# A change to a kernel

A Trainium2 kernel in raw Bass. Each change is traced through the code before it is run; then its result is given, and at the end why.

## The inputs

The reference program's inputs, by name, type and shape:

~~~text
x: float32 [32, 64, 128]
ctx_1024: float32 [32, 1601, 128]
mask_BxS2_bk0: bool [32, 1601]
L0_xattn_ln_x_g: float32 [128]
L0_xattn_ln_x_b: float32 [128]
L0_xattn_ln_l_g: float32 [128]
L0_xattn_ln_l_b: float32 [128]
L0_xattn_Wq: float32 [128, 1024]
L0_xattn_Wkv: float32 [128, 2048]
L0_xattn_Wout: float32 [1024, 128]
L0_xattn_ln_o_g: float32 [128]
L0_xattn_ln_o_b: float32 [128]
L0_attn_Wq: float32 [128, 128]
L0_attn_bq: float32 [128]
L0_attn_Wk: float32 [128, 128]
L0_attn_bk: float32 [128]
L0_attn_Wv: float32 [128, 128]
L0_attn_bv: float32 [128]
L0_attn_Wo: float32 [128, 128]
L0_attn_bo: float32 [128]
L0_attn_slopes: float32 [16]
L0_ffn_clip_x: float32 [1]
L0_ffn_clip_down: float32 [1]
L0_ffn_w_gate: float32 [352, 128]
L0_ffn_w_up: float32 [352, 128]
L0_ffn_w_down: float32 [128, 352]
~~~

## The kernel

This version passes the check below. Parts that the changes do not touch are left out, as marked.

~~~python
from contextlib import ExitStack
import numpy as np
import concourse.bass as bass
from concourse import mybir
F32 = mybir.dt.float32
F16 = mybir.dt.float16
BF16 = mybir.dt.bfloat16
U8 = mybir.dt.uint8
I32 = mybir.dt.int32
ALU = mybir.AluOpType
ACT = mybir.ActivationFunctionType
AX = mybir.AxisListType
B, M, N, D, H, E = 32, 64, 1601, 128, 16, 64
HQ = H * M
PAIRS = B // 2
P = 128
HALF = HQ // 2
LAG = 2
RING = 4
SRING = 2
EPS = 1e-5
AH, AE = 16, 8
FF = 352
FC = [(0, 128), (128, 128), (256, 96)]
TOK = B * M
# ... lines 26 to 29 left out
class Plan:
    def __init__(self, first, at):
# ... lines 32 to 34 left out
        self.CH = self.FULL + 1
        self.TILES = self.CH + 1
# ... lines 37 to 42 left out
        self.STEPS = len(self.steps)
        self.GROUPS = -(-self.CH // 4)
        self.PARTS = self.KEYS // 512 + 1
        self.JOB_T, self.JOB_Q = 0, self.GROUPS
        self.JOB_MAX = self.JOB_Q + 4
# ... lines 48 to 54 stand in the diff
    def chunk(self, tile):
        return self.CH - 1 if tile == 1 else tile - 2
    def jobs_at(self, t):
        steps = self.at["T"] + self.at["Q"] + self.at["MAX"] + [self.at["MT"]]
# ... lines 59 to 76 stand in the diff
    es = ExitStack()
    with es:
        sb = lambda name, shape, dt: es.enter_context(nc.sbuf_tensor(name, shape, dt))
        def happened(value):
            return not isinstance(value, int) or value > 0
# ... lines 82 to 127 left out
        s_kexp_ready = es.enter_context(nc.semaphore("kexp_ready"))
        s_lat_loaded = [es.enter_context(nc.semaphore(f"lat_loaded{k}")) for k in range(2)]
        s_lat_moments = es.enter_context(nc.semaphore("lat_moments"))
        s_lat_rstd = es.enter_context(nc.semaphore("lat_rstd"))
        s_lat_stored = es.enter_context(nc.semaphore("lat_stored"))
        s_lat_ve = es.enter_context(nc.semaphore("lat_ve"))
        s_lhat_ready = es.enter_context(nc.semaphore("lhat_ready"))
        s_lnT_ready = es.enter_context(nc.semaphore("lnT_ready"))
        s_lt_ready = es.enter_context(nc.semaphore("lt_ready"))
        s_mask32_ready = es.enter_context(nc.semaphore("mask32_ready"))
        s_mask_col = es.enter_context(nc.semaphore("mask_col"))
        s_maskbias_ready = es.enter_context(nc.semaphore("maskbias_ready"))
# ... lines 140 to 145 left out
        s_rstd_a = es.enter_context(nc.semaphore("rstd_a"))
        s_rstd_b = es.enter_context(nc.semaphore("rstd_b"))
# ... lines 148 to 156 stand in the diff
        s_raw_zero = es.enter_context(nc.semaphore("raw_zero"))
        s_rden_ready = es.enter_context(nc.semaphore("rden_ready"))
# ... lines 159 to 161 left out
        s_attn_b = es.enter_context(nc.semaphore("attn_b"))
        s_self_scores = es.enter_context(nc.semaphore("self_scores"))
# ... lines 164 to 180 left out
        s_values_done = es.enter_context(nc.semaphore("values_done"))
        s_vblk_ready = es.enter_context(nc.semaphore("vblk_ready"))
        s_x1_ready = es.enter_context(nc.semaphore("x1_ready"))
        s_x2_ready = es.enter_context(nc.semaphore("x2_ready"))
# ... lines 185 to 187 left out
        s_xhat_ready = es.enter_context(nc.semaphore("xhat_ready"))
        s_xmax_row = es.enter_context(nc.semaphore("xmax_row"))
        s_xmax_one = es.enter_context(nc.semaphore("xmax_one"))
# ... lines 191 to 208 stand in the diff
        qkc_l = sb("qkc_l", [P, 2, HQ], F16)
        qkl_h = sb("qkl_h", [P, HQ], F16)
        qkl_l = sb("qkl_l", [P, HQ], F16)
        mrow = sb("mrow", [1, HQ], F16)
        mT = sb("mT", [8, P], F16)
        mx = sb("mx", [P, 8, 4], F32)
# ... lines 215 to 225 stand in the diff
        rstd = sb("rstd", [P, WHOLE.CH], F32)
        a_h = sb("a_h", [P, 2, H, D], F16)
        a_l = sb("a_l", [P, 2, H, D], F16)
# ... lines 229 to 235 left out
        def words(at, *shape):
            n = int(np.prod(shape))
            v = arena[:, at:at + n]
            if len(shape) == 2:
                v = v.rearrange("p (a b) -> p a b", a=shape[0])
            if len(shape) == 3:
                v = v.rearrange("p (a b c) -> p a b c", a=shape[0], b=shape[1])
            return v
# ... lines 244 to 247 left out
        lat = words(11264, PAIRS, D)
        lt_hi = words(13312, 1024).bitcast(F16).rearrange("p (a b) -> p a b", a=PAIRS)
        lt_lo = words(8704, 1024).bitcast(F16).rearrange("p (a b) -> p a b", a=PAIRS)
# ... lines 251 to 256 left out
        diag = words(11872, D)
        lnT_all = x2_all[:, :, :].rearrange("p a b -> p (a b)").bitcast(F16).rearrange("p (a b) -> p a b", a=2)
        ltT_all = xf_all[:, :, :].rearrange("p a b -> p (a b)").bitcast(F16).rearrange("p (a b) -> p a b", a=2)
        z_c = [words(0, 2, HQ), words(2048, 2, HQ)]
# ... lines 261 to 267 stand in the diff
        xq32 = words(6144, 2048)
        hq = words(8192, 3072).bitcast(BF16).rearrange("p (a b) -> p a b", a=3)
        xq = words(11264, 1024).bitcast(BF16).rearrange("p (a b) -> p a b", a=PAIRS)
        xqT = words(12288, 1024).bitcast(BF16)
# ... lines 272 to 282 left out
        rows = {k: sb(f"row_{k}", [P, D], F32) for k in ("go", "bo", "abo", "abv")}
        cols = {k: sb(f"col_{k}", [P, 1], F32) for k in ("gx", "bx", "gl", "bl", "bq", "bk")}
        slope_row = sb("slope_row", [P, AH], F32)
        clip_row = sb("clip_row", [P, 2], F32)
# ... lines 287 to 292 stand in the diff
        early = sb("early", [P, 2], F32)
        early_flag = sb("early_flag", [P, 1], I32)
# ... lines 295 to 316 left out
        qT = sb("qT", [P, D], F32)
        kT = sb("kT", [P, D], F32)
# ... lines 319 to 327 left out
        bank = [es.enter_context(nc.psum_tensor(f"bank{k}", [P, 512], F32)) for k in range(8)]
        ubank, sbank, jbank, abank = bank[0:2], bank[2:4], bank[4:6], bank[6:8]
        SETUP = ([("wq", 0), ("wq", 1), ("early", 0)] + [("wk", k) for k in range(4)] + [("A", k) for k in range(8)]
# ... lines 331 to 345 left out
            cl, hg = divmod(k, 4)
            return t[:, cl, 8 * (hg // 2) + hg % 2:8 * (hg // 2) + 8:2, :]
# ... lines 348 to 360 stand in the diff
            for back in range(2):
                if since > back:
                    tail(plan, i - 1 - back, (j + 1 + back) % 2, s + back * 2 * plan.STEPS)
        def drain_pairs(plan, tail):
            for s in range(4 * plan.STEPS):
                if s < 2 * plan.STEPS:
                    tail(plan, PAIRS - 1, 1, s)
                    tail(plan, PAIRS - 2, 0, s + 2 * plan.STEPS)
                else:
                    tail(plan, PAIRS - 1, 1, s)
        block = es.enter_context(nc.Block())
        @block.sync
        def _(sp):
            def load_ctx(plan, b, par):
                mid = plan.FIRST + plan.FULL * P
                sp.dma_start(raw[:, par, 0:plan.FULL, :], ctx[bass.ds(b, 1), plan.FIRST:mid, :].rearrange("o (p c) d -> (o p) c d", c=plan.FULL)).then_inc(s_ctx_loaded[par], 16)
                for half in range(2 if plan.PAIRED else 1):
                    sp.dma_start(raw[M * half:M * half + plan.TAIL, par, plan.FULL, :], ctx[bass.ds(b, 1), mid:N, :].rearrange("o p d -> (o p) d")).then_inc(s_ctx_loaded[par], 16)
            def load_queries(n):
                sp.dma_start(lnT[:, :, :], lnT_dram[:, :, bass.ds(n * M, M)].rearrange("s d q -> d s q")).then_inc(s_lnT_loaded, 16)
            def load_latents(n, par):
# ... lines 382 to 388 stand in the diff
                sp.wait_ge(s_jobs_taken, n * plan.JOBS + plan.JOBS)
                sp.dma_start(mrow[0:1, :], mT[:, :]).then_inc(s_shift_loaded, 16)
# ... lines 391 to 398 left out
            def rden_rows(b, par, pair):
# ... lines 400 to 405 left out
                for odd in range(2):
                    sp.dma_start(rdenb[E * odd:E * odd + E, :, M * par:M * par + M], row[odd].partition_broadcast(E)).then_inc(s_den_loaded, 16)
            def load_x(p):
                if happened(p):
                    sp.wait_ge(s_x1_ready, p)
                sp.dma_start(xpair[:, :], x[bass.ds(p * 2, 2), :, :].rearrange("b q d -> (b q) d")).then_inc(s_x_loaded, 16)
            sp.dma_start(lat, x.rearrange("(a b) q d -> (b q) a d", b=2)).then_inc(s_in_lat, 16)
# ... lines 413 to 415 left out
            for k, w in (("go", lno_g), ("bo", lno_b), ("abo", a_bo), ("abv", a_bv)):
                sp.dma_start(rows[k][:, :], w.partition_broadcast(P)).then_inc(s_in_rows, 16)
# ... lines 418 to 422 left out
            def attention(plan):
# ... lines 424 to 432 stand in the diff
                sp.dma_start(lnT_dram.rearrange("s d q -> d s q"), lnT_all).then_inc(s_lat_stored, 16)
# ... lines 434 to 440 stand in the diff
                sp.wait_ge(s_jobs_made, plan.JOB_Q + 4)
# ... lines 442 to 451 left out
                def body(i, j, since, last):
                    for k in range(2):
                        b, par = i * 2 + k, k
# ... lines 455 to 461 stand in the diff
                        if not last:
                            sp.wait_ge(s_values_done, b * plan.STEPS + plan.LAT)
# ... lines 464 to 494 left out
        def _(pool):
# ... lines 496 to 499 left out
            g.memset(ident[:, :], 0.0).then_inc(s_pool_c, 1)
            g.memset(ones[:, :], 1.0)
            g.memset(bmask_tmp[:, :], 1.0)
            g.memset(nhalf[:, :], -0.5).then_inc(s_pool_c, 1)
            pool.wait_ge(s_pool_c, 2)
            g.affine_select(out=ident[:, :], in_=ident[:, :], pattern=[[-1, P]], compare_op=ALU.not_equal,
                            fill=1.0, base=0, channel_multiplier=1).then_inc(s_ident, 1)
            g.affine_select(out=blockmask[:, :], in_=bmask_tmp[:, :], pattern=[[-AE, AH]], compare_op=ALU.is_ge,
                            fill=0.0, base=0, channel_multiplier=1).then_inc(s_pool_c, 1)
# ... lines 509 to 521 stand in the diff
                g.memset(mask_bias[plan][:, :, :], 0.0)
            g.memset(hmax[:, :], 0.0).then_inc(s_consts, 1)
            pool.wait_ge(s_consts, 1)
            for r in range(2):
                pool.wait_ge(s_lat_moments, r + 1)
                g.tensor_tensor(sve[:, :], smv[:, :, 1], epsrow[:, :], ALU.add).then_inc(s_lat_ve, 1)
                pool.wait_ge(s_lat_ve, r + 1)
                g.tensor_tensor(srs[:, :], sve[:, :], nhalf[:, :], ALU.pow).then_inc(s_lat_rstd, 1)
            masked, count = setup_done("mask", WHOLE)
            pool.wait_ge(masked, count)
            def ahead(plan, n, par, t):
                at, CH = plan.at, plan.CH
                if t == at["RSTD"]:
                    pool.wait_ge(s_ctx_moments, n + 1)
                    g.tensor_tensor(ve[:, 0:CH], mv[:, 0:CH, 1], epsrow[:, 0:CH], ALU.add).then_inc(s_ctx_ve, 1)
                    pool.wait_ge(s_ctx_ve, n + 1)
                    g.tensor_tensor(rstd[:, 0:CH], ve[:, 0:CH], nhalf[:, 0:CH], ALU.pow).then_inc(s_ctx_rstd, 1)
                if t == at["MASK"]:
                    pool.wait_ge(s_xhat_ready, n + 1)
# ... lines 541 to 560 stand in the diff
                    r = (at["P0"], at["P1"]).index(s)
                    pool.wait_ge(s_moments_a, p * 2 + r + 1)
# ... lines 563 to 575 stand in the diff
                if s == at["P2"]:
                    pool.wait_ge(s_moments_b, p + 1)
                    g.tensor_tensor(sve[:, 2:3], smv[:, 2:3, 1], epsrow[:, 0:1], ALU.add).then_inc(s_ve_b, 1)
                    pool.wait_ge(s_ve_b, p + 1)
                    g.tensor_tensor(srs[:, 2:3], sve[:, 2:3], nhalf[:, 0:1], ALU.pow).then_inc(s_rstd_b, 1)
            def attention(plan):
                for t in range(plan.STEPS):
                    ahead(plan, 0, 0, t)
                for t in range(plan.STEPS):
                    prep(plan, 0, 0, t)
                    ahead(plan, 1, 1, t)
# ... lines 587 to 593 stand in the diff
                            ahead(plan, i * 2 + k + 2, k, t)
                        background(plan, i, j, since, s, tail)
# ... lines 596 to 602 left out
                drain_pairs(plan, tail)
# ... lines 604 to 609 left out
        def _(act):
# ... lines 611 to 641 left out
            def prep(plan, n, par, t):
                for j in plan.jobs_at(t):
                    bk = jbank[j % 2]
                    if j < plan.JOB_Q:
                        m, width = j - plan.JOB_T, min(4, plan.CH - 4 * (j - plan.JOB_T)) * P
                        act.wait_ge(s_jobs_made, n * plan.JOBS + j + 1)
                        a.activation(xtT_h[:, par, 512 * m:512 * m + width], bk[:, 0:width], ACT.Copy).then_inc(s_xtT_hi, 1)
                    elif j < plan.JOB_MAX:
                        q = j - plan.JOB_Q
                        act.wait_ge(s_jobs_made, n * plan.JOBS + j + 1)
                        hf, cl = divmod(q, 2)
                        col = slice(HALF * hf, HALF * hf + HALF)
                        if q == 1 and happened(n):
                            act.wait_ge(s_scores_ready, (n - 1) * plan.STEPS + plan.LAT)
                        if cl == 0:
                            a.activation(qkc_h[:, par, col], bk[:, :], ACT.Identity, bias=ident[:, 127:128]).then_inc(s_qk_hi, 1)
                        else:
                            a.activation(qkl_h[:, col], bk[:, :], ACT.Copy).then_inc(s_qk_hi, 1)
            def probs(plan, i, k, t):
# ... lines 661 to 679 stand in the diff
            def copy_latents_part(plan, b, pair, k, j, h):
                act.wait_ge(s_values_done, b * plan.STEPS + min(h + 1, plan.LAT))
                if k == 0 and h == 0 and happened(pair - 1):
                    act.wait_ge(s_attn_a, (pair - 2) * 3 + 1)
                a.activation(z_l[j][:, k, HALF * h:HALF * h + HALF], ubank[h][:, :], ACT.Copy).then_inc(s_ul_copied, 1)
            def tail(plan, p, j, s):
                at = plan.at
                if s == at["XHT_OUT"]:
                    act.wait_ge(s_attn_a, p * 3 + 2)
                    a.activation(xhT[:, :], abank[0][:, 0:P], ACT.Copy).then_inc(s_xhT_ready, 1)
                if s == at["QKV_OUT"]:
                    act.wait_ge(s_attn_a, p * 3 + 3)
                    if happened(p):
                        act.wait_ge(s_self_scores, 2 * p)
                    a.activation(qT[:, :], abank[0][:, 0:P], ACT.Identity, bias=cols["bq"][:, :])
                    a.activation(kT[:, :], abank[0][:, P:2 * P], ACT.Identity, bias=cols["bk"][:, :]).then_inc(s_qk_ready, 1)
                if s == at["EXP"]:
                    act.wait_ge(s_tsc_shifted, p + 1)
                    flat = tsc[:, :, :].rearrange("p h k -> p (h k)")
                    a.activation(flat, flat, ACT.Exp).then_inc(s_sprobs_ready, 1)
                if s in at["PT_OUT"]:
                    m = at["PT_OUT"].index(s)
                    act.wait_ge(s_attn_b, p * 7 + 3 + m)
                    a.activation(pT[:, 4 * m:4 * m + 4, :].rearrange("p h q -> p (h q)"), abank[1][:, :], ACT.Copy).then_inc(s_pT_ready, 1)
                if s == at["CXT_OUT"]:
                    act.wait_ge(s_attn_b, p * 7 + 6)
                    a.activation(cxT[:, :], abank[1][:, 0:P], ACT.Copy).then_inc(s_cxT_ready, 1)
            def attention(plan):
# ... lines 708 to 710 left out
                def body(i, j, since, last):
                    for s in range(2 * plan.STEPS):
                        k, t = divmod(s, plan.STEPS)
                        b = i * 2 + k
                        more = not (last and k == 1)
# ... lines 716 to 722 stand in the diff
                            copy_context_part(plan, b - 1, i - 1 + k, 1 - k, (j + 1 + k) % 2, t - LAG + 2)
# ... lines 724 to 739 left out
                drain_pairs(plan, tail)
# ... lines 741 to 764 left out
        def _(pe):
            mm = nc.tensor.matmul
# ... lines 767 to 769 left out
            for q, (kind, k) in enumerate(SETUP):
                bk = setup_bank(kind, k)
                if q >= 8:
                    emptied, count = setup_done(*SETUP[q - 8])
# ... lines 774 to 806 left out
                if kind == "A":
                    cl, hg = divmod(k, 4)
                    formed, count = setup_done("wk", 3)
                    pe.wait_ge(formed, count)
                    for c in range(4):
                        h = head_of(hg, c)
                        rws = slice(E * (h % 2), E * (h % 2) + E)
# ... lines 814 to 840 left out
            def job(plan, n, par, j):
# ... lines 842 to 850 left out
                elif j < plan.JOB_MAX:
                    if j == plan.JOB_Q:
                        pe.wait_ge(s_lnT_loaded, 16 * n + 16)
                    hf, cl = divmod(j - plan.JOB_Q, 2)
# ... lines 855 to 859 left out
                elif j < plan.JOB_MT:
# ... lines 861 to 868 left out
                    else:
                        rest = plan.KEYS - 512 * part
# ... lines 871 to 879 left out
            def scores(plan, i, k, t):
# ... lines 881 to 889 left out
                parts = [(bk[r * hf:r * hf + r, :] if half is None else bk[0:r, :], slice(HALF * hf, HALF * hf + HALF))
# ... lines 891 to 902 left out
                if tile == 0:
                    for dst, col in parts:
                        op = mm(dst, onesrow[0:1, 0:r], mrow[0:1, col], start=False, stop=True)
                op.then_inc(s_scores_ready, 1)
# ... lines 907 to 931 stand in the diff
                    q = at["ST1"].index(s)
# ... lines 933 to 939 stand in the diff
                        for cl, z in enumerate((z_c, z_l)):
                            for odd in range(2):
                                col = slice((2 * c + odd) * E, (2 * c + odd) * E + E)
# ... lines 943 to 952 left out
                if s == at["XHT"]:
                    pe.wait_ge(s_xh_ready, p + 1)
                    nc.tensor.transpose(abank[0][:, 0:P], xh[:, :], ident[:, :]).then_inc(s_attn_a, 1)
                if s == at["QKV"]:
                    pe.wait_ge(s_xhT_ready, p + 1)
                    mm(abank[0][:, 0:P], awT[:, 0, :], xhT[:, :], start=True, stop=True)
                    mm(abank[0][:, P:2 * P], awT[:, 1, :], xhT[:, :], start=True, stop=True)
                    for k in range(2):
# ... lines 961 to 977 stand in the diff
                    if m == 1:
# ... lines 979 to 982 left out
                    op.then_inc(s_attn_b, 1)
                if s == at["PV"]:
                    pe.wait_ge(s_pT_ready, 2 * p + 2)
                    pe.wait_ge(s_vblk_ready, p + 1)
# ... lines 987 to 989 left out
                    op.then_inc(s_attn_b, 1)
                if s == at["CXT"]:
                    pe.wait_ge(s_cx_ready, p + 1)
                    nc.tensor.transpose(abank[1][:, 0:P], cx[:, :], ident[:, :]).then_inc(s_attn_b, 1)
                if s == at["WO"]:
                    pe.wait_ge(s_cxT_ready, p + 1)
                    mm(abank[1][:, 0:P], cxT[:, :], awT[:, 3, :], start=True, stop=True).then_inc(s_attn_b, 1)
            def attention(plan):
# ... lines 998 to 1000 left out
                def body(i, j, since, last):
                    for s in range(2 * plan.STEPS):
                        k, t = divmod(s, plan.STEPS)
                        b = i * 2 + k
                        more = not (last and k == 1)
# ... lines 1006 to 1011 stand in the diff
                            values(plan, b - 1, 1 - k, t - LAG + plan.STEPS)
# ... lines 1013 to 1022 left out
                body(PAIRS - 2, 0, 2, False)
# ... lines 1024 to 1030 stand in the diff
                attention(WINDOW)
            with pe.Else():
                attention(WHOLE)
# ... lines 1034 to 1037 left out
            mm(bank[0][:, P:P + 1], ones[0:1, :], fst[0:1, 1:2], start=True, stop=True).then_inc(s_xmax_ready, 1)
# ... lines 1039 to 1043 left out
            pe.wait_ge(s_x2_ready, PAIRS)
# ... lines 1045 to 1067 left out
        def _(dve):
# ... lines 1069 to 1121 left out
            for kind, k in SETUP:
# ... lines 1123 to 1131 left out
                if kind == "mask":
                    dve.wait_ge(s_setup_made, setup_made(kind, k))
                    view = lambda r, c0, c1: bk[0:r, c0 * B:c1 * B].rearrange("p (c b) -> p b c", b=B)
                    tail = P if k.PAIRED else k.TAIL
# ... lines 1136 to 1183 left out
            def ahead(plan, n, par, t):
                at, CH = plan.at, plan.CH
# ... lines 1186 to 1202 left out
            def prep(plan, n, par, t):
                at, CH, JOBS = plan.at, plan.CH, plan.JOBS
                for j in plan.jobs_at(t):
# ... lines 1206 to 1211 left out
                    elif j < plan.JOB_MAX:
                        q = j - plan.JOB_Q
                        dve.wait_ge(s_qk_hi, 4 * n + q + 1)
                        hf, cl = divmod(q, 2)
                        col = slice(HALF * hf, HALF * hf + HALF)
                        if cl == 0:
                            v.scalar_tensor_tensor(qkc_l[:, par, col], bk[:, :], ident[:, 127:128], qkc_h[:, par, col], ALU.add, ALU.subtract).then_inc(s_jobs_taken, 1)
                        else:
                            v.tensor_tensor(qkl_l[:, col], bk[:, :], qkl_h[:, col], ALU.subtract).then_inc(s_jobs_taken, 1)
# ... lines 1221 to 1226 left out
                            v.tensor_reduce(negm[:, :], mx[:, :, 0:plan.PARTS], AX.X, ALU.max, negate=True).then_inc(s_negm_ready, 1)
                    else:
# ... lines 1229 to 1246 stand in the diff
                    if happened(b):
                        dve.wait_ge(s_den_stored, 16 * b)
                    v.tensor_tensor(rcol[:, :], dcol[:, 0, :], dcol[:, 1, :], ALU.add).then_inc(s_dsum_ready, 1)
# ... lines 1250 to 1257 left out
            def tail(plan, p, j, s):
# ... lines 1259 to 1268 left out
                if s == at["X1"]:
# ... lines 1270 to 1277 left out
                    v.tensor_tensor(x1[:, :], t1[:, :], xpair[:, :], ALU.add).then_inc(s_x1_ready, 1)
# ... lines 1279 to 1284 left out
                if s == at["VBLK"]:
                    v.tensor_tensor(x1b[:, :], x1[:, :], rows["abo"][:, :], ALU.add)
                    dve.wait_ge(s_qk_ready, p + 1)
                    for half in range(2):
                        rws = slice(64 * half, 64 * half + 64)
                        for k in range(2):
                            src = abank[0][rws, (2 + k) * P:(3 + k) * P].rearrange("p (a b e) -> p a b e", b=2, e=AE)[:, :, half, :]
                            bias = rows["abv"][rws, :].rearrange("p (a b e) -> p a b e", b=2, e=AE)[:, :, half, :]
                            op = v.tensor_tensor(vblk[rws, k, :, 9 * half:9 * half + AE], src, bias, ALU.add)
                    op.then_inc(s_vblk_ready, 1)
# ... lines 1295 to 1301 stand in the diff
                        v.tensor_reduce(smax[:, :], tsc[:, :, :], AX.X, ALU.max).then_inc(s_smax_ready, 1)
                if s == at["CX"]:
                    dve.wait_ge(s_attn_b, p * 7 + 5)
                    src = abank[1][:, 0:8 * 18].rearrange("p (a b e) -> p a b e", b=2, e=AE + 1)
                    v.reciprocal(sden[:, :, :].unsqueeze(3), src[:, :, :, AE:AE + 1]).then_inc(s_sden_ready, 1)
                    dve.wait_ge(s_sden_ready, p + 1)
                    v.tensor_tensor(cx[:, :].rearrange("p (a b e) -> p a b e", b=2, e=AE), src[:, :, :, 0:AE],
                                    sden[:, :, :].unsqueeze(3).to_broadcast([P, 8, 2, AE]), ALU.mult).then_inc(s_cx_ready, 1)
                if s == at["X2"]:
                    dve.wait_ge(s_attn_b, p * 7 + 7)
                    v.tensor_tensor(x2[:, :], abank[1][:, 0:D], x1b[:, :], ALU.add).then_inc(s_x2_ready, 1)
                    dve.wait_ge(s_x2_ready, p + 1)
                    moments(x2[:, :], 2).then_inc(s_moments_b, 1)
                if s == at["XF"]:
# ... lines 1316 to 1320 left out
                    v.tensor_reduce(amax[:, bass.ds(p, 1)], xf, AX.X, ALU.max, apply_absolute_value=True).then_inc(s_pair_done, 1)
            def attention(plan):
# ... lines 1323 to 1328 left out
                def body(i, j, since, last):
                    for s in range(2 * plan.STEPS):
                        k, t = divmod(s, plan.STEPS)
                        b = i * 2 + k
# ... lines 1333 to 1339 stand in the diff
                            ahead(plan, b + 2, k, t)
                        if k == 1:
# ... lines 1342 to 1422 left out
~~~

## The check

Each version is built for the chip and then run in the instruction-level simulator with its race detector on. The run must end, and the outputs must be finite and agree with the reference within bounds. A version can fail by a data race, a semaphore race, a deadlock, NaN or inf, wrong values, a read of memory that it has not written, or a refusal by the build. The simulator fills memory that was never written with NaN and refuses most reads of bytes that still belong to an earlier tile. The race detector takes semaphore waits and drains, with what follows from them, as order. Queue order serves between TensorE's matmuls and transposes, except in the row-tile case below; on another engine it does not order a compute instruction's write after an earlier compute instruction's read, whatever the distance. It also counts as data races, when nothing orders them, two engines on one PSUM bank and 32-partition quadrant, reads included; two matmuls from different row tiles of one tiling mode into one bank and quadrant; and two Pool instructions in which different Q7 cores both read or both write the same 16 partitions, the cores being counted from each operand's start partition. A wait on an engine's compute instruction covers its earlier compute instructions. Most reads of SBUF or PSUM bytes last written under another tensor's name are refused, padding included.

## Change 1, to the kernel above

~~~diff
--- before.py
+++ after.py
@@ -48,7 +48,6 @@
         self.JOB_MT = self.JOB_MAX + 8 * self.PARTS
         self.JOBS = self.JOB_MT + 1
         self.at = at
-        self.POOL_LO = [t for t in range(self.STEPS) if t not in at["DVE_LO"]]
     def rows(self, t):
         tile, half = self.steps[t]
         return P if half is None or tile > 1 else (M, self.TAIL)[tile]
@@ -59,18 +58,18 @@
         return [j for j, step in enumerate(steps) if step == t]
 WHOLE = Plan(0, dict(
     STATS={14: (0, 5), 15: (5, 9), 16: (9, 13)}, AGGR=17, RSTD=18, XHAT=20, MASK=21,
-    T=[0.5, 1.5, 2.5, 3.5], Q=[4.5, 5.5, 6.5, 7.5], XT=8, XLO={9: (0, 3), 10: (3, 6), 11: (6, 9), 12: (9, 11), 13: (11, 13)},
+    T=[0.5, 1.5, 2.5, 3.5], Q=[4.5, 5.5, 6.5, 7.5], XV={8: (0, 3), 9: (3, 6), 10: (6, 9), 11: (9, 11), 12: (11, 13)},
     MAX=[11 + m // 3 + 0.5 * (m % 3 > 0) for m in range(32)], MT=23,
-    DVE_LO=[4, 5, 6, 7], RDEN=8,
+    RDEN=8,
     ST1=[10, 11, 14, 15], YN=[13, 17], ST2=17, M0=19, P0=19, X1=21, M1=22, P1=23, XH=24, XHT=25, XHT_OUT=26, QKV=27, QKV_OUT=28,
-    VBLK=29, KEXP=[30, 31], SC=[34, 36], ALIBI=[35, 37], SHIFT=38, EXP=40, PT=[41, 43], PT_OUT=[42, 44],
+    VBLK=29, KEXP=30, SC=34, ALIBI=[35, 37], SHIFT=38, EXP=40, PT=[41, 43], PT_OUT=[42, 44],
     PV=45, CX=47, CXT=48, CXT_OUT=49, WO=50, X2=51, P2=51, XF=53))
 WINDOW = Plan(N - 448, dict(
     STATS={1: (0, 4)}, AGGR=1, RSTD=2, XHAT=6, MASK=6,
-    T=[0], Q=[0, 1, 1, 1.5], XT=2, XLO={3: (0, 4)}, MAX=[2, 2.5, 3, 3.5, 4, 4.5, 4.5, 5], MT=5.5,
-    DVE_LO=[], RDEN=3,
+    T=[0], Q=[0, 1, 1, 1.5], XV={2: (0, 4)}, MAX=[2, 2.5, 3, 3.5, 4, 4.5, 4.5, 5], MT=5.5,
+    RDEN=3,
     ST1=[3, 4, 7, 8], YN=[6, 9], ST2=9, M0=10, P0=10, X1=11, M1=11, P1=12, XH=13, XHT=14, XHT_OUT=14, QKV=15, QKV_OUT=15,
-    VBLK=16, KEXP=[16, 17], SC=[18, 21], ALIBI=[18, 22], SHIFT=22, EXP=23, PT=[24, 25], PT_OUT=[24, 25],
+    VBLK=16, KEXP=16, SC=18, ALIBI=[18, 19], SHIFT=20, EXP=22, PT=[24, 25], PT_OUT=[24, 25],
     PV=26, CX=27, CXT=28, CXT_OUT=28, WO=29, X2=30, P2=30, XF=31))
 def program(nc, x, ctx, mask, lnx_g, lnx_b, lnl_g, lnl_b, wq, wkv, wout, lno_g, lno_b,
             a_wq, a_bq, a_wk, a_bk, a_wv, a_bv, a_wo, a_bo, slopes, clip_x, clip_d, w_gate, w_up, w_down, out):
@@ -148,9 +147,6 @@
         s_ve_a = es.enter_context(nc.semaphore("ve_a"))
         s_ve_b = es.enter_context(nc.semaphore("ve_b"))
         s_pool_c = es.enter_context(nc.semaphore("pool_c"))
-        s_probs_hi_ready = es.enter_context(nc.semaphore("probs_hi_ready"))
-        s_probs_lo_dve = es.enter_context(nc.semaphore("probs_lo_dve"))
-        s_probs_lo_pool = es.enter_context(nc.semaphore("probs_lo_pool"))
         s_probs_ready = es.enter_context(nc.semaphore("probs_ready"))
         s_qk_hi = es.enter_context(nc.semaphore("qk_hi"))
         s_qk_ready = es.enter_context(nc.semaphore("qk_ready"))
@@ -191,18 +187,16 @@
         s_xmax_ready = es.enter_context(nc.semaphore("xmax_ready"))
         s_xqT_ready = es.enter_context(nc.semaphore("xqT_ready"))
         s_xq_ready = es.enter_context(nc.semaphore("xq_ready"))
-        s_xt_hi_ready = es.enter_context(nc.semaphore("xt_hi_ready"))
         s_xtT_hi = es.enter_context(nc.semaphore("xtT_hi"))
-        s_xt_lo_ready = es.enter_context(nc.semaphore("xt_lo_ready"))
+        s_xv_ready = es.enter_context(nc.semaphore("xv_ready"))
         s_y_ready = es.enter_context(nc.semaphore("y_ready"))
         s_ctx_loaded = [es.enter_context(nc.semaphore(f"ctx_loaded{k}")) for k in range(2)]
         lnT_dram = nc.dram_tensor("lnT_dram", [2, D, TOK], F16).ap()
         ltT_dram = nc.dram_tensor("ltT_dram", [2, D, TOK], F16).ap()
-        lt_dram = nc.dram_tensor("lt_dram", [TOK, 2, D], F16).ap()
+        lt_dram = nc.dram_tensor("lt_dram", [TOK, D], F32).ap()
         den_dram = nc.dram_tensor("den_dram", [2, HQ], F32).ap()
         raw = sb("raw", [P, 2, WHOLE.CH, D], F32)
-        xt_h = sb("xt_h", [P, 2, WHOLE.CH, D], F16)
-        xt_l = sb("xt_l", [P, 2, WHOLE.CH, D], F16)
+        xv = sb("xv", [P, 2, WHOLE.CH, D], F32)
         xtT_h = sb("xtT_h", [P, 2, WHOLE.CH * P], F16)
         xtT_l = sb("xtT_l", [P, 2, WHOLE.CH * P], F16)
         qkc_h = sb("qkc_h", [P, 2, HQ], F16)
@@ -215,11 +209,9 @@
         negm = sb("negm", [P, 8], F32)
         maskbias = sb("maskbias", [P, 2, WHOLE.CH], F32)
         p32 = sb("p32", [P, RING, HALF], F32)
-        p_h = sb("p_h", [P, RING, HALF], F16)
-        p_l = sb("p_l", [P, RING, HALF], F16)
         lnT = sb("lnT", [P, 2, M], F16)
         ltT = sb("ltT", [P, 2, 2, M], F16)
-        lt = sb("lt", [P, 2, 2, D], F16)
+        lt = sb("lt", [P, 2, D], F32)
         st = sb("st", [P, WHOLE.CH, 6], F32)
         mv = sb("mv", [P, WHOLE.CH, 2], F32)
         ve = sb("ve", [P, WHOLE.CH], F32)
@@ -261,7 +253,7 @@
         z_l = [words(4096, 2, HQ), words(6144, 2, HQ)]
         rdenb = words(8192, 8, 2 * M)
         y_n = words(9216, 8, 2 * M)
-        kexp = words(10240, 2, AH, M)
+        kexp = words(10240, 2, AH // 2, M)
         tsc = words(12288, AH, M)
         pT = words(13312, 8, P)
         hT = words(0, 3, TOK)
@@ -287,6 +279,7 @@
         dist = sb("dist", [P, M], F32)
         alibi = sb("alibi", [P, AH, M], F32)
         blockmask = sb("blockmask", [P, AH], F32)
+        halfmask = sb("halfmask", [P, AH // 2], F32)
         bmask_tmp = sb("bmask_tmp", [P, AH], F32)
         mask_row = {p: sb(f"mask_row_{p.KEYS}", [P, B, p.CH], F32) for p in (WHOLE, WINDOW)}
         mask_bias = {p: sb(f"mask_bias_{p.KEYS}", [P, B, p.CH], F32) for p in (WHOLE, WINDOW)}
@@ -348,13 +341,6 @@
         by_head = lambda bk: bk[:, :].rearrange("p (h d) -> p h d", h=4)
         SETUP_ACT = sum(LAST[j] == "act" for j, _ in SETUP)
         SETUP_DVE = sum(LAST[j] == "dve" for j, _ in SETUP)
-        def rest_done(plan, b, t, back):
-            t -= back
-            if t < 0:
-                b, t = b - 1, t + plan.STEPS
-            if t in plan.at["DVE_LO"]:
-                return s_probs_lo_dve, b * len(plan.at["DVE_LO"]) + plan.at["DVE_LO"].index(t) + 1
-            return s_probs_lo_pool, b * len(plan.POOL_LO) + plan.POOL_LO.index(t) + 1
         def slot_of(plan, k, t):
             return (k * plan.STEPS + t) % RING
         def background(plan, i, j, since, s, tail):
@@ -382,7 +368,7 @@
                 cols_of = bass.ds(n * M, M)
                 sp.dma_start(ltT[:, par, :, :], ltT_dram[:, :, cols_of].rearrange("s d q -> d s q")).then_inc(s_lat_loaded[par], 16)
                 for half in range(2):
-                    sp.dma_start(lt[M * half:M * half + M, par, :, :], lt_dram[cols_of, :, :]).then_inc(s_lat_loaded[par], 16)
+                    sp.dma_start(lt[M * half:M * half + M, par, 0:127], lt_dram[cols_of, 0:127]).then_inc(s_lat_loaded[par], 16)
             def load_rows(plan, n, par):
                 sp.wait_ge(s_jobs_made, n * plan.JOBS + plan.JOB_MT)
                 sp.dma_start(xtT_h[127:128, par, 0:plan.CH * P], onesrow[:, 0:plan.CH * P]).then_inc(s_shift_loaded, 16)
@@ -424,9 +410,8 @@
                 sp.wait_ge(s_raw_zero, 1)
                 load_ctx(plan, 0, 0)
                 load_ctx(plan, 1, 1)
-                sp.wait_ge(s_lt_ready, 2)
-                sp.dma_start(lt_dram[:, 0, :].rearrange("(a p) d -> p a d", p=P), lt_hi).then_inc(s_lat_stored, 16)
-                sp.dma_start(lt_dram[:, 1, :].rearrange("(a p) d -> p a d", p=P), lt_lo).then_inc(s_lat_stored, 16)
+                sp.wait_ge(s_lhat_ready, 2)
+                sp.dma_start(lt_dram[:, 0:127].rearrange("(a p) d -> p a d", p=P), lat[:, :, 0:127]).then_inc(s_lat_stored, 16)
                 sp.wait_ge(s_lnT_ready, 2)
                 sp.dma_start(lnT[:, :, :], lnT_all[:, :, 0:M]).then_inc(s_lnT_loaded, 16)
                 sp.wait_ge(s_lnT_ready, 8)
@@ -434,7 +419,7 @@
                 stored, count = setup_done("ltT", 3)
                 sp.wait_ge(stored, count)
                 sp.dma_start(ltT_dram.rearrange("s d q -> d s q"), ltT_all).then_inc(s_lat_stored, 16)
-                sp.wait_ge(s_lat_stored, 64)
+                sp.wait_ge(s_lat_stored, 48)
                 load_latents(0, 0)
                 load_latents(1, 1)
                 sp.wait_ge(s_consts, 1)
@@ -455,7 +440,7 @@
                         pair, side = (i, j) if k == 1 else (i - 1, 1 - j)
                         more = not (last and k == 1)
                         if not last:
-                            sp.wait_ge(s_xt_lo_ready, b + 1)
+                            sp.wait_ge(s_xv_ready, b + 1)
                             load_ctx(plan, b + 2, par)
                         if since or k == 1:
                             den_rows(b - 1, 1 - par, side)
@@ -509,13 +494,15 @@
             pool.wait_ge(s_pool_c, 3)
             g.affine_select(out=blockmask[:, :], in_=blockmask[:, :], pattern=[[AE, AH]], compare_op=ALU.is_ge,
                             fill=0.0, base=AE - 1, channel_multiplier=-1).then_inc(s_pool_c, 1)
+            pool.wait_ge(s_pool_c, 4)
+            g.tensor_tensor(halfmask[:, :], blockmask[:, 0:8], blockmask[:, 8:16], ALU.add)
             g.iota(dist[:, :], pattern=[[1, M]], base=0, channel_multiplier=-1, allow_small_or_imprecise_dtypes=True)
             g.memset(zrow[:, :], 0.0)
             g.memset(epsrow[:, :], EPS)
             g.memset(magic[:, :], MAGIC)
             g.memset(onesrow[:, :], 1.0)
-            g.memset(xt_l[:, :, :, 127:128], 0.0)
-            g.memset(xt_h[:, :, :, 127:128], 1.0)
+            g.memset(xv[:, :, :, 127:128], 1.0)
+            g.memset(lt[:, :, 127:128], 1.0)
             g.memset(vblk[:, :, :, :], 0.0).then_inc(s_pool_c, 1)
             for plan in (WHOLE, WINDOW):
                 g.memset(mask_row[plan][:, :, :], 0.0)
@@ -541,20 +528,16 @@
                     g.tensor_copy(raw[:, par, 0:CH, 127:128], mask_row[plan][:, bass.ds(n, 1), :].rearrange("p o c -> p c o")).then_inc(s_mask_col, 1)
             def prep(plan, n, par, t):
                 at, CH = plan.at, plan.CH
-                if t == at["XT"]:
-                    g.tensor_copy(maskbias[:, par, 0:CH], mask_bias[plan][:, bass.ds(n, 1), :].rearrange("p o c -> p (o c)")).then_inc(s_maskbias_ready, 1)
-                if t in at["XLO"]:
-                    c0, c1 = at["XLO"][t]
-                    pool.wait_ge(s_xt_hi_ready, n + 1)
-                    op = g.tensor_tensor(xt_l[:, par, c0:c1, 0:127], raw[:, par, c0:c1, 0:127], xt_h[:, par, c0:c1, 0:127], ALU.subtract)
+                if t in at["XV"]:
+                    c0, c1 = at["XV"][t]
+                    if c0 == 0:
+                        pool.wait_ge(s_xhat_ready, n + 1)
+                        if happened((n - 1) * plan.STEPS):
+                            pool.wait_ge(s_values_done, (n - 1) * plan.STEPS)
+                        g.tensor_copy(maskbias[:, par, 0:CH], mask_bias[plan][:, bass.ds(n, 1), :].rearrange("p o c -> p (o c)")).then_inc(s_maskbias_ready, 1)
+                    op = g.tensor_copy(xv[:, par, c0:c1, 0:127], raw[:, par, c0:c1, 0:127])
                     if c1 == CH:
-                        op.then_inc(s_xt_lo_ready, 1)
-            def rest(plan, i, k, t):
-                if t in plan.at["DVE_LO"]:
-                    return
-                gg, r, slot = (i * 2 + k) * plan.STEPS + t, plan.rows(t), slot_of(plan, k, t)
-                pool.wait_ge(s_probs_hi_ready, gg + 1)
-                g.tensor_tensor(p_l[0:r, slot, :], p32[0:r, slot, :], p_h[0:r, slot, :], ALU.subtract).then_inc(s_probs_lo_pool, 1)
+                        op.then_inc(s_xv_ready, 1)
             def tail(plan, p, j, s):
                 at = plan.at
                 if s in (at["P0"], at["P1"]):
@@ -563,13 +546,12 @@
                     g.tensor_tensor(sve[:, r:r + 1], smv[:, r:r + 1, 1], epsrow[:, 0:1], ALU.add).then_inc(s_ve_a, 1)
                     pool.wait_ge(s_ve_a, p * 2 + r + 1)
                     g.tensor_tensor(srs[:, r:r + 1], sve[:, r:r + 1], nhalf[:, 0:1], ALU.pow).then_inc(s_rstd_a, 1)
-                if s in at["KEXP"]:
-                    k = at["KEXP"].index(s)
+                if s == at["KEXP"]:
                     pool.wait_ge(s_qk_ready, p + 1)
                     if happened(2 * p):
                         pool.wait_ge(s_self_scores, 2 * p)
-                    g.tensor_tensor(kexp[:, k, :, :], kT[:, k * M:k * M + M].unsqueeze(1).to_broadcast([P, AH, M]),
-                                    blockmask[:, :].unsqueeze(2).to_broadcast([P, AH, M]), ALU.mult).then_inc(s_kexp_ready, 1)
+                    g.tensor_tensor(kexp, kT[:, :].rearrange("p (k m) -> p k m", k=2).unsqueeze(2).to_broadcast([P, 2, AH // 2, M]),
+                                    halfmask[:, :].unsqueeze(1).unsqueeze(3).to_broadcast([P, 2, AH // 2, M]), ALU.mult).then_inc(s_kexp_ready, 1)
                 if s == at["SHIFT"]:
                     pool.wait_ge(s_smax_ready, p + 1)
                     g.tensor_tensor(tsc[:, :, :], tsc[:, :, :], smax[:, :].unsqueeze(2).to_broadcast([P, AH, M]), ALU.subtract).then_inc(s_tsc_shifted, 1)
@@ -587,7 +569,6 @@
                 def body(i, j, since, last):
                     for s in range(2 * plan.STEPS):
                         k, t = divmod(s, plan.STEPS)
-                        rest(plan, i, k, t)
                         if not (last and k == 1):
                             prep(plan, i * 2 + k + 1, 1 - k, t)
                         if not last:
@@ -661,19 +642,12 @@
                 b = i * 2 + k
                 gg, tile, r, slot = b * plan.STEPS + t, plan.steps[t][0], plan.rows(t), slot_of(plan, k, t)
                 act.wait_ge(s_scores_ready, gg + 1)
-                formed, count = rest_done(plan, b, t, RING)
-                if happened(count):
-                    act.wait_ge(formed, count)
+                if happened(gg - RING + 1):
+                    act.wait_ge(s_values_done, gg - RING + 1)
                 if t == plan.LAT:
                     act.wait_ge(s_maskbias_ready, b + 1)
                 bias = zrow[0:r, :] if tile == 0 else maskbias[0:r, k, plan.chunk(tile):plan.chunk(tile) + 1]
                 a.activation(p32[0:r, slot, :], sbank[t % SRING][0:r, :], ACT.Exp, bias=bias).then_inc(s_probs_ready, 1)
-            def heads(plan, i, k, t):
-                gg, r, slot = (i * 2 + k) * plan.STEPS + t, plan.rows(t), slot_of(plan, k, t)
-                act.wait_ge(s_probs_ready, gg + 1)
-                if happened(gg - RING + 1):
-                    act.wait_ge(s_values_done, gg - RING + 1)
-                a.activation(p_h[0:r, slot, :], p32[0:r, slot, :], ACT.Copy).then_inc(s_probs_hi_ready, 1)
             def copy_context_part(plan, b, pair, k, j, h):
                 act.wait_ge(s_values_done, b * plan.STEPS + plan.STEPS - 1 + h)
                 a.activation(z_c[j][:, k, HALF * h:HALF * h + HALF], ubank[h][:, :], ACT.Copy).then_inc(s_uc_copied, 1)
@@ -716,7 +690,6 @@
                         if more:
                             prep(plan, b + 1, 1 - k, t - 0.5)
                         probs(plan, i, k, t)
-                        heads(plan, i, k, t)
                         if more:
                             prep(plan, b + 1, 1 - k, t)
                         if t in (LAG - 2, LAG - 1) and (since or k == 1):
@@ -907,25 +880,26 @@
             def values(plan, b, k, t):
                 tile, half = plan.steps[t]
                 slot = slot_of(plan, k, t)
-                formed, count = rest_done(plan, b, t, 0)
-                pe.wait_ge(formed, count)
+                pe.wait_ge(s_probs_ready, b * plan.STEPS + t + 1)
                 halves = (0, 1) if half is None else (half,)
                 if tile == 0 and happened(2 * b - 1 + max(halves)):
                     pe.wait_ge(s_uc_copied, 2 * b - 1 + max(halves))
                 if tile == 1:
                     pe.wait_ge(s_ul_copied, 2 * b + max(halves) + 1)
-                    pe.wait_ge(s_xt_lo_ready, b + 1)
+                    pe.wait_ge(s_xv_ready, b + 1)
                 r = M if half is None else plan.rows(t)
                 parts = [(ubank[hf], slice(r * hf, r * hf + r) if half is None else slice(0, r)) for hf in halves]
                 c = plan.chunk(tile)
-                v_h, v_l = (lt[:, k, 0, :], lt[:, k, 1, :]) if tile == 0 else (xt_h[:, k, c, :], xt_l[:, k, c, :])
+                rows_of = lt[:, k, :] if tile == 0 else xv[:, k, c, :]
                 for bk, at in parts:
-                    mm(bk[:, :], v_h[at, :], p_h[at, slot, :], start=tile < 2, stop=False)
-                for bk, at in parts:
-                    mm(bk[:, :], v_l[at, :], p_h[at, slot, :], start=False, stop=False)
-                for bk, at in parts:
-                    op = mm(bk[:, :], v_h[at, :], p_l[at, slot, :], start=False, stop=tile in (0, plan.TILES - 1))
+                    op = mm(bk[:, :], rows_of[at, :], p32[at, slot, :], start=tile < 2, stop=tile in (0, plan.TILES - 1))
                 op.then_inc(s_values_done, 1)
+            def before_self_scores(plan, p, j, s):
+                if s == plan.at["SC"]:
+                    pe.wait_ge(s_kexp_ready, p + 1)
+                    pe.wait_ge(s_vblk_ready, p + 1)
+                    if happened(p):
+                        pe.wait_ge(s_x2_ready, p)
             def tail(plan, p, j, s):
                 at = plan.at
                 if s in at["ST1"]:
@@ -933,7 +907,7 @@
                     if q == 0:
                         pe.wait_ge(s_uc_copied, 4 * p + 4)
                         if happened(p):
-                            pe.wait_ge(s_vblk_ready, p)
+                            pe.wait_ge(s_self_scores, 2 * p - 1)
                     if q == 2:
                         pe.wait_ge(s_yn_done, 2 * p + 1)
                     for c in (2 * q, 2 * q + 1):
@@ -961,17 +935,12 @@
                         for half in range(2):
                             op = mm(abank[0][64 * half:64 * half + 64, (2 + k) * P:(3 + k) * P], xhT[:, k * M:k * M + M], awT[:, 2, :], start=True, stop=True)
                     op.then_inc(s_attn_a, 1)
-                if s in at["SC"]:
-                    hf = at["SC"].index(s)
-                    pe.wait_ge(s_kexp_ready, 2 * p + 2)
-                    if hf == 0 and happened(p):
-                        pe.wait_ge(s_x2_ready, p)
-                    if hf == 1:
-                        pe.wait_ge(s_self_scores, 2 * p + 1)
-                    for k in range(2):
-                        op = mm(abank[1][64 * k:64 * k + 64, :], qT[:, k * M:k * M + M],
-                                kexp[:, k, 8 * hf:8 * hf + 8, :], start=True, stop=True)
-                    op.then_inc(s_attn_b, 1)
+                if s == at["SC"]:
+                    for hf in range(2):
+                        rws = slice(64 * hf, 64 * hf + 64)
+                        for k in range(2):
+                            op = mm(abank[hf][64 * k:64 * k + 64, :], qT[rws, k * M:k * M + M], kexp[rws, k, :, :], start=True, stop=True)
+                        op.then_inc(s_attn_b, 1)
                 if s in at["PT"]:
                     m = at["PT"].index(s)
                     pe.wait_ge(s_sprobs_ready, p + 1)
@@ -1006,6 +975,7 @@
                         scores(plan, i, k, t)
                         if more:
                             prep(plan, b + 1, 1 - k, t)
+                        background(plan, i, j, since, s, before_self_scores)
                         if t >= LAG:
                             values(plan, b, k, t - LAG)
                         elif since or k == 1:
@@ -1024,7 +994,10 @@
                 body(PAIRS - 1, 1, 2, True)
                 for t in range(plan.STEPS - LAG, plan.STEPS):
                     values(plan, B - 1, 1, t)
-                drain_pairs(plan, tail)
+                def drained(plan, p, j, s):
+                    before_self_scores(plan, p, j, s)
+                    tail(plan, p, j, s)
+                drain_pairs(plan, drained)
                 pe.wait_ge(s_probs_ready, B * plan.STEPS)
             pe.wait_ge(s_early_ready, 1)
             with pe.If(pe.value_load(early_flag[0:1, 0:1], min_val=0, max_val=1) == 0):
@@ -1229,18 +1202,8 @@
                         if happened(48 * n):
                             dve.wait_ge(s_shift_loaded, 48 * n)
                         v.tensor_copy(mT[:, :], bk[0:8, 0:P]).then_inc(s_jobs_taken, 1)
-                if t == at["XT"]:
-                    dve.wait_ge(s_xhat_ready, n + 1)
-                    if happened((n - 1) * plan.STEPS):
-                        dve.wait_ge(s_values_done, (n - 1) * plan.STEPS)
-                    v.tensor_copy(xt_h[:, par, 0:CH, 0:127], raw[:, par, 0:CH, 0:127]).then_inc(s_xt_hi_ready, 1)
             def ctx_count(plan, n, par):
                 return (n - par) * 8 * plan.CTX_DMAS + 16 * plan.CTX_DMAS
-            def rest(plan, i, k, t):
-                if t in plan.at["DVE_LO"]:
-                    gg, r, slot = (i * 2 + k) * plan.STEPS + t, plan.rows(t), slot_of(plan, k, t)
-                    dve.wait_ge(s_probs_hi_ready, gg + 1)
-                    v.tensor_tensor(p_l[0:r, slot, :], p32[0:r, slot, :], p_h[0:r, slot, :], ALU.subtract).then_inc(s_probs_lo_dve, 1)
             def normalise(plan, b, t):
                 if t == plan.at["RDEN"]:
                     dve.wait_ge(s_den_col, 32 * b + 32)
@@ -1295,7 +1258,7 @@
                 if s in at["ALIBI"]:
                     hf = at["ALIBI"].index(s)
                     dve.wait_ge(s_attn_b, p * 7 + 1 + hf)
-                    v.scalar_tensor_tensor(tsc[:, 8 * hf:8 * hf + 8, :], abank[1][:, :].rearrange("p (h k) -> p h k", k=M), AE ** -0.5,
+                    v.scalar_tensor_tensor(tsc[:, 8 * hf:8 * hf + 8, :], abank[hf][:, :].rearrange("p (h k) -> p h k", k=M), AE ** -0.5,
                                            alibi[:, 8 * hf:8 * hf + 8, :], ALU.mult, ALU.add).then_inc(s_self_scores, 1)
                     if hf == 1:
                         dve.wait_ge(s_self_scores, 2 * p + 2)
@@ -1333,7 +1296,6 @@
                         more = not (last and k == 1)
                         if more:
                             prep(plan, b + 1, 1 - k, t - 0.5)
-                        rest(plan, i, k, t)
                         if more:
                             prep(plan, b + 1, 1 - k, t)
                         if not last:
~~~

### Trace

1. Hunks in order.
- Plan: `POOL_LO` and `DVE_LO` go; `XT`/`XLO` become `XV`; `KEXP` and `SC` become single steps; WINDOW `ALIBI=[18, 19]`, `SHIFT=20`, `EXP=22`.
- Semaphores: three `probs_*` and `xt_hi`/`xt_lo` go; `s_xv_ready` comes.
- Buffers: `lt_dram`, `lt`, `xv` in F32; `p_h`, `p_l` go; `kexp` halves; `halfmask` is new.
- SP: loads and stores columns 0:127 of `lt`; waits on `s_lhat_ready` 2, `s_lat_stored` 48, `s_xv_ready`.
- Pool: writes `halfmask`; memsets column 127 of `xv` and `lt`; copies `raw` to `xv`; one `kexp` op.
- ACT: `probs` waits on `s_values_done`; `heads` goes.
- PE: `values` is one fp32 matmul per part; `before_self_scores`; ST1 waits on `s_self_scores` `2 * p - 1`; SC writes `abank[hf]` from rows `64 * hf`.
- DVE: `XT` and `rest` go; ALIBI reads `abank[hf]`.

2. `s_lat_stored`. Before: hi, lo, lnT, ltT = 64. Now: lt, lnT, ltT = 3 × 16 = 48, which matches. `lt_dram[:, 0:127]` is written and read over the same columns. Column 127 of `lt` comes from the memset, and the load writes only 0:127. `lat` shares arena words 11264–13312 with the new `kexp` (10240–11264 now, adjacent), `tsc` and `diag`. The store ends before `sp.wait_ge(s_lat_stored, 48)`, which precedes `load_latents`. The increments of `s_lhat_ready`, and any later setup write over `lat`, are left out. Space: `xv` equals `xt_h` + `xt_l`, `p_h` and `p_l` free 8 KiB, so the total falls.

3. `halfmask`. `s_pool_c`: ident 1, nhalf 2, first select 3, second select 4. `pool.wait_ge(s_pool_c, 4)` covers the final `blockmask`, and the `vblk` memset makes 5 as before. `pool.wait_ge(s_consts, 1)` waits on a later Pool instruction, so it covers `halfmask` and both new memsets for Pool readers. Values: `blockmask[p, h]` is 1 for `p // 8 == h`. For p=70, h=8 and `halfmask[70, 0]` = 1. Rows 64..127 then give heads 8..15 under `hf = 1`, and rows 0..63 give heads 0..7. This agrees with `tsc[:, 8 * hf:8 * hf + 8, :]`.

4. `p32` ring. For gg=4, ACT waits `s_values_done` ≥ 1, the matmul that read slot 0 at gg=0. PE issues scores(t) before values(t−2), and values(0) needs only probs(0), so no cycle forms. For gg=9 the wait is 6, values(5), slot 1 both times. WHOLE has 28 steps (XF=53, drain of 4 × STEPS) by its tables and WINDOW 8 or so; the `steps` lines are left out. `slot_of` is unchanged. Did PE lose a wait? It now waits `s_probs_ready` `b * STEPS + t + 1` directly on the writer, which closes the question.

5. `xv` and `maskbias`. At `c0 == 0` Pool waits `s_xhat_ready` n+1 and `s_values_done` `(n - 1) * STEPS`. That count covers every values of batch n−2, the last reader of `xv[:, par]`, and through them probs of n−2, the last reader of `maskbias[:, par]`. In WINDOW the wait comes at t=2, and PE issues the last values of n−2 at t=1, so it is met. `raw` 0:127 is read; the Pool mask write touches column 127 only. SP's reload waits `s_xv_ready` b+1, the last chunk copy, which covers the earlier copies. Previously that chain included DVE's XT copy, issued after the T-job evacuations. The T transposes read `raw` on PE, and Pool's new waits do not name them. For the reload of batch n=b: does anything order T jobs of b before `load_ctx(b + 2)`? SP's `load_rows` for batch b waits `s_jobs_made` `n * JOBS + JOB_MT`. Its place relative to `load_ctx` lies in lines left out; the old chain through DVE is gone, so this is possible but undecided.

6. SC row tiles. `hf = 0` uses rows 0..63 into `abank[0]`; `hf = 1` uses rows 64..127 into `abank[1]`. The Trainium skill, page "PSUM — Partial Sum Buffer", states that different row tiles cannot access one bank together, while column tiles may. Inside SC each bank has one row tile and the `k` loop gives column tiles. Neighbours: QKV writes `abank[0][64 * half...]` from row 0, and is covered by `s_vblk_ready`. The following PT transposes wait `s_sprobs_ready`. `s_attn_b` still gains 2 at SC, so `p * 7` holds.

7. `abank[0]` before SC. ACT's QKV_OUT and DVE's VBLK read it. `before_self_scores` waits `s_vblk_ready` p+1, and VBLK itself waits `s_qk_ready`. `s_kexp_ready` now gains 1 per pair, and the wait is p+1. `abank[1]` of pair p−1 is last read at X2, covered by `s_x2_ready` p. `background` passes the same p and s to both callbacks; in the drain `drained` calls it first.

8. `abank[0]` after SC, with ST1 of the next pair. ALIBI hf=0 of pair p raises `s_self_scores` to 2p+1; ST1 of pair p+1 waits 2(p+1)−1 = 2p+1, which matches. Is the wait issued after SC on PE's queue? A tail step s belongs to pair i−1 when s < 2·STEPS, and to i−2 otherwise.
- WINDOW, STEPS=8: SC=18 falls at s=2 and ALIBI at s=2, 3; ST1[0]=3 is at s=3. SC precedes it, so no cycle.
- WHOLE, STEPS near 26–28: SC=34 < 2·STEPS, in the same body as ST1 of that pair; the next pair's ST1 is a body later.
If the later ST1 steps also use `abank[1]`, ALIBI hf=1 would need cover. The ST1 destination lines are left out; the old wait on `s_vblk_ready` points to `abank[0]`.

9. WINDOW step s=2, cross-engine cycle. PE: scores(2), prep, then waits for kexp (Pool s=0), vblk (DVE s=0) and x2 (step 30, the previous body), then values(0). Pool's KEXP at s=0 precedes its XV wait at s=2. DVE's ALIBI at s=2 waits only on SC. SHIFT at s=4 follows `smax` at s=3. No wait runs backwards.

10. `kexp`, `tsc` reuse. `kexp` of pair p waits `s_self_scores` 2p, ALIBI hf=1 of p−1, which waited on both SC groups. `tsc` for pair p is written at ALIBI after SC(p), which waited x2(p−1), itself after PT(p−1). `qT` keeps its wait 2p.

11. `values` operands. Both are fp32 in SBUF; the output is 512 fp32, one bank. For `half is None` the row tiles go to `ubank[0]` and `ubank[1]`, the same pattern as before, with each bank seeing one tile per step. Is tile 0's new write ordered against earlier readers? The `s_uc_copied` and `s_ul_copied` waits stay. `lt` reloads wait `s_values_done` `b * STEPS + LAT`, unchanged. A chain that orders PE's read of `lt[:, :, 127]` after the memset passes through SP's `s_consts` wait; SP waits `s_consts` only after `load_latents(0, 0)`, but then drives `load_rows`, on whose `mrow` scores of tile 0 depend.

12. Weighing. All printed counts agree, and no printed line shows a certain fault. The possible faults are races: the `raw` reload against the T transposes (step 5) and the new `abank[0]` use. The riskiest new access is SC into `abank[0]`, closed by `pe.wait_ge(s_vblk_ready, p + 1)` before and `pe.wait_ge(s_self_scores, 2 * p - 1)` after. The forecast is a pass, with a data race as the alternative.

Verdict before the run: it passes the check (chance of passing: 60 in 100).

### Result

The version passed the check.

## Why change 1 passed

A near version failed with a data race:

~~~text
RaceCondition: Serialization hazard (Pool instruction with Q7 core 0 writing SBUF partitions 64-79 then Pool instruction with Q7 core 4 writing SBUF partitions 64-79): the earlier instruction is Pool instruction #16 and engine Pool is only synchronized with Pool instructions through #14 when the current instruction issues; two Q7 cores both reading, or both writing, the same 16 SBUF partitions at the same time can corrupt data and hang the Pool engine (seen on trn2 hardware). Make the Pool engine wait for the earlier instruction's completion before it issues the current one.
Earlier instruction:
[cut]
~~~

From that version to this one:

~~~diff
--- before.py
+++ after.py
@@ -496,6 +496,5 @@
                             fill=0.0, base=AE - 1, channel_multiplier=-1).then_inc(s_pool_c, 1)
             pool.wait_ge(s_pool_c, 4)
-            for hf in range(2):
-                g.tensor_copy(halfmask[64 * hf:64 * hf + 64, :], blockmask[64 * hf:64 * hf + 64, 8 * hf:8 * hf + 8])
+            g.tensor_tensor(halfmask[:, :], blockmask[:, 0:8], blockmask[:, 8:16], ALU.add)
             g.iota(dist[:, :], pattern=[[1, M]], base=0, channel_multiplier=-1, allow_small_or_imprecise_dtypes=True)
             g.memset(zrow[:, :], 0.0)
@@ -896,4 +895,10 @@
                     op = mm(bk[:, :], rows_of[at, :], p32[at, slot, :], start=tile < 2, stop=tile in (0, plan.TILES - 1))
                 op.then_inc(s_values_done, 1)
+            def before_self_scores(plan, p, j, s):
+                if s == plan.at["SC"]:
+                    pe.wait_ge(s_kexp_ready, p + 1)
+                    pe.wait_ge(s_vblk_ready, p + 1)
+                    if happened(p):
+                        pe.wait_ge(s_x2_ready, p)
             def tail(plan, p, j, s):
                 at = plan.at
@@ -932,8 +937,4 @@
                     op.then_inc(s_attn_a, 1)
                 if s == at["SC"]:
-                    pe.wait_ge(s_kexp_ready, p + 1)
-                    pe.wait_ge(s_vblk_ready, p + 1)
-                    if happened(p):
-                        pe.wait_ge(s_x2_ready, p)
                     for hf in range(2):
                         rws = slice(64 * hf, 64 * hf + 64)
@@ -975,4 +976,5 @@
                         if more:
                             prep(plan, b + 1, 1 - k, t)
+                        background(plan, i, j, since, s, before_self_scores)
                         if t >= LAG:
                             values(plan, b, k, t - LAG)
@@ -993,5 +995,8 @@
                 for t in range(plan.STEPS - LAG, plan.STEPS):
                     values(plan, B - 1, 1, t)
-                drain_pairs(plan, tail)
+                def drained(plan, p, j, s):
+                    before_self_scores(plan, p, j, s)
+                    tail(plan, p, j, s)
+                drain_pairs(plan, drained)
                 pe.wait_ge(s_probs_ready, B * plan.STEPS)
             pe.wait_ge(s_early_ready, 1)
~~~

The weakest place is the new Pool instruction that builds `halfmask`. The check counts Q7 cores from each operand's start partition, and treats two Pool instructions as a race when different cores both write, or both read, the same 16 partitions and nothing orders the two.

The near version looped `g.tensor_copy(halfmask[64 * hf:64 * hf + 64, :], ...)`. For `hf = 1` the output starts at partition 64, so core 0 writes partitions 64-79. The next instruction, `g.iota(dist[:, :], ...)`, starts at partition 0, so core 4 writes partitions 64-79. No wait lies between them. The message names Pool instruction #16 with synchronization only through #14, which fits `pool.wait_ge(s_pool_c, 4)` covering the last `blockmask` select and neither copy; #16 is likely the second copy and the current instruction likely the iota.

The passing line, `g.tensor_tensor(halfmask[:, :], blockmask[:, 0:8], blockmask[:, 8:16], ALU.add)`, starts every operand at partition 0, so core k keeps partitions 16k to 16k+15, as in its neighbours. The values agree: each partition has a single 1 in `blockmask`, and the other half adds 0.

The rule comes from the check and the message, which reports corruption and a Pool hang on trn2.

The trace in hindsight. One printed statement is false: step 2 says that `lat` shares arena words with the new `kexp`, but `kexp` now ends at word 11264, where `lat` starts, as that step's own numbers show; of the three buffers named there, only `tsc` and `diag` overlap `lat`. Step 3 checked the wait and the values of `halfmask` but never the Q7 core rule, the hazard that the near version hit; step 12 named SC into `abank[0]` as the riskiest access instead. Steps 2, 4, 5, 8 and 11 rested on left-out lines or guesses: the writers over `lat`, the values of `STEPS`, the place of `load_rows`, the bank of ST1 and the chain to `mrow`. The pass settles, for the detector and the executed path only, the reload of `raw` against the T jobs in step 5, the ST1 doubt in step 8 and the order of `lt[:, :, 127:128]` in step 11.

To carry over. When a change adds a Pool instruction, check the start partition of each operand against the neighbouring Pool instructions. A slice that starts at partition 64 beside a full-height operand puts different Q7 cores on the same 16 partitions, which is a race when both write or both read them, unless a wait on Pool or an explicit drain separates the two.
